# A change to a kernel

A Trainium2 kernel in raw Bass. Each change is traced through the code before it is run; then its result is given, and at the end why.

## The inputs

From the reference program:

~~~python
kernel_name = 'mk_flamingo_gated_d1_seqx_r4_5b3756'
~~~

The reference program's inputs, by name, type and shape:

~~~text
x: float32 [8, 256, 1024]
ctx_4096: float32 [8, 256, 1024]
g_xattn: float32 [1]
g_ffn: float32 [1]
L0_ffn_gate_w: float32 [2752, 1024]
L0_ffn_up_w: float32 [2752, 1024]
L0_ffn_down_w: float32 [1024, 2752]
L0_ffn_gate_w_scale: float32 []
L0_ffn_up_w_scale: float32 []
L0_ffn_down_w_scale: float32 []
L0_ffn_gate_in_scale: float32 []
L0_ffn_up_in_scale: float32 []
L0_ffn_down_in_scale: float32 []
~~~

## The kernel

This version passes the check below.

~~~python
from contextlib import ExitStack
import concourse.bass as bass
from concourse import mybir
P = 128
BATCH, SEQ, DIM, INNER = 8, 256, 1024, 2752
TT = SEQ // P
KD = DIM // P
HALVES = DIM // 512
PAIRS = -(-INNER // 256)
KI = 2 * PAIRS
TAIL = INNER - (PAIRS - 1) * 256
DTAIL = INNER - (KI - 1) * P
FULL = PAIRS - 1
EPS = 1e-5
FP8_MAX = 448.0
MIN_NORMAL = 2.0 ** -6
ROUND = 2.0 ** 20
SCORE_SCALE = float(SEQ) ** -0.5
def gated_xattn_ffn(nc, x, ctx, ctx_t, scalars, gate_main, gate_tail, up_main, up_tail,
                    down_main, down_tail, out):
    f32, bf16, u16 = mybir.dt.float32, mybir.dt.bfloat16, mybir.dt.uint16
    ALU, ACT, AX = mybir.AluOpType, mybir.ActivationFunctionType, mybir.AxisListType
    es = ExitStack()
    with es:
        def sb(name, shape, dt):
            return es.enter_context(nc.sbuf_tensor(name, shape, dt))
        def ps(name):
            return es.enter_context(nc.psum_tensor(name, [P, 512], f32))
        def sem(name):
            return es.enter_context(nc.semaphore(name))
        w_gate = sb("w_gate", [P, PAIRS, KD, 256], bf16)
        w_up = sb("w_up", [P, PAIRS, KD, 256], bf16)
        w_down = sb("w_down", [P, KI, DIM], bf16)
        hq = sb("hq", [P, KI, SEQ], bf16)
        qT = sb("qT", [P, 2, KD, SEQ], bf16)
        xs = [sb(f"x_row{i}", [P, TT, DIM], f32) for i in range(2)]
        ctx_sb = sb("ctx_sb", [P, TT, DIM], f32)
        ctxT = sb("ctxT", [P, KD, SEQ], f32)
        lnT = sb("lnT", [P, KD, SEQ], f32)
        probs = lnT[:, 0:TT, :]
        z = lnT[:, :, :].rearrange("p (s a) n -> p s (a n)", s=2)
        qrow = sb("qrow", [P, 2, DIM], bf16)
        stage = qrow[:, :, :].rearrange("p a n -> p (a n)").bitcast(f32).rearrange("p (s n) -> p s n", s=2)
        zmag = sb("zmag", [P, 2, DIM], bf16)
        act_sb = sb("act_sb", [P, 2, 512], f32)
        hmag = sb("hmag", [P, 2, 512], bf16)
        ident = sb("ident", [P, P], f32)
        ident_b = sb("ident_b", [P, P], bf16)
        sc = sb("sc", [P, 8], f32)
        fac = sb("fac", [P, 8], f32)
        stats = sb("stats", [P, TT, HALVES, 6], f32)
        mv = sb("mv", [P, TT, 2], f32)
        veps = sb("veps", [P, TT], f32)
        rstd = sb("rstd", [P, TT], f32)
        nhalf = sb("nhalf", [P, TT], f32)
        nm = sb("nm", [P, TT], f32)
        rs2 = sb("rs2", [P, 2, TT], f32)
        nm2 = sb("nm2", [P, 2, TT], f32)
        rs2r = sb("rs2r", [P, 2, TT], f32)
        nm2r = sb("nm2r", [P, 2, TT], f32)
        mx = sb("mx", [P, TT], f32)
        nmx = sb("nmx", [P, TT], f32)
        den = sb("den", [P, TT], f32)
        rden = sb("rden", [P, TT], f32)
        ps_gate = [ps("ps_gate0"), ps("ps_gate1")]
        ps_up = [ps("ps_up0"), ps("ps_up1")]
        ps_down = [ps("ps_down0"), ps("ps_down1")]
        ps_misc = [ps("ps_misc0"), ps("ps_misc1")]
        s_scal = sem("scalars_loaded")
        s_x = [[sem(f"x_loaded{i}_{t}") for t in range(TT)] for i in range(2)]
        s_ctx = sem("ctx_loaded")
        s_ctxt = sem("ctxT_loaded")
        s_wgu = [sem(f"gate_up_weights{p}") for p in range(PAIRS)]
        s_wd = [sem(f"down_weights{h}") for h in range(2)]
        s_store = [sem(f"out_stored{t}") for t in range(TT)]
        s_pad = sem("padding_zeroed")
        s_ident = sem("identity_zeroed")
        s_const = sem("constants_ready")
        s_tanh = sem("tanh_ready")
        s_fac = sem("factors_ready")
        s_var = sem("variance_ready")
        s_rstd = sem("rstd_ready")
        s_nm1 = sem("norm1_ready")
        s_staged = sem("ln_staged")
        s_lnx = sem("ln_transposed")
        s_lne = sem("lnT_written")
        s_score = sem("scores_done")
        s_max = sem("max_ready")
        s_exp = sem("exp_done")
        s_prob = sem("probs_ready")
        s_att = sem("attended")
        s_x1 = sem("x1_ready")
        s_nm2 = sem("norm2_ready")
        s_zmag = sem("scaled_z_ready")
        s_z = sem("z_ready")
        s_q = sem("q_ready")
        s_qx = sem("q_transposed")
        s_qe = sem("qT_written")
        s_gate = sem("gate_done")
        s_up = sem("up_done")
        s_silu = sem("silu_done")
        s_h = sem("hidden_made")
        s_hq = sem("hidden_quantised")
        s_down = sem("down_done")
        s_out = sem("out_ready")
        s_dve = sem("dve_chain")
        NG = TT * HALVES
        NJ = 2 * TT
        def first(b):
            return isinstance(b, int) and b == 0
        block = es.enter_context(nc.Block())
        @block.sync
        def _(sp):
            sp.dma_start(sc[:, :], scalars.to_broadcast([P, 8])).then_inc(s_scal, 16)
            def load_x(a, t, odd):
                sp.dma_start(xs[odd][:, t, :], x[bass.ds(a, 1), t * P:(t + 1) * P, :].rearrange("o p n -> p (o n)"))\
                    .then_inc(s_x[odd][t], 16)
            def load_ctxt(a):
                sp.dma_start(ctxT[:, :, :], ctx_t[bass.ds(a, 1), :, :, :].rearrange("o p k n -> p (o k) n"))\
                    .then_inc(s_ctxt, 16)
            def load_ctx(a):
                sp.dma_start(ctx_sb[:, :, :], ctx[bass.ds(a, 1), :, :].rearrange("o (t p) n -> p (o t) n", p=P))\
                    .then_inc(s_ctx, 16)
            def store(b, t, odd):
                sp.wait_ge(s_out, NG * b + HALVES * (t + 1))
                sp.dma_start(out[bass.ds(b, 1), t * P:(t + 1) * P, :].rearrange("o p n -> p (o n)"), xs[odd][:, t, :])\
                    .then_inc(s_store[t], 16)
            def row(b, odd, following):
                if following:
                    sp.wait_ge(s_score, b + 2)
                    load_ctxt(b + 2)
                    sp.wait_ge(s_att, NG * b + 2 * NG)
                    load_ctx(b + 2)
                for t in range(TT):
                    store(b, t, odd)
                    if following:
                        sp.wait_ge(s_store[t], 16 * b + 16)
                        load_x(b + 2, t, odd)
            for t in range(TT):
                load_x(0, t, 0)
            load_ctxt(0)
            load_ctx(0)
            for t in range(TT):
                load_x(1, t, 1)
            sp.wait_ge(s_score, 1)
            load_ctxt(1)
            sp.wait_ge(s_att, NG)
            load_ctx(1)
            with sp.Fori(0, BATCH - 3, 2) as b:
                row(b, 0, True)
                row(b + 1, 1, True)
            row(BATCH - 2, 0, False)
            row(BATCH - 1, 1, False)
            for t in range(TT):
                sp.wait_ge(s_store[t], 16 * BATCH)
        @block.gpsimd
        def _(pool):
            pool.memset(w_gate[:, FULL, :, TAIL:256], 0.0).then_inc(s_pad, 1)
            pool.memset(w_up[:, FULL, :, TAIL:256], 0.0).then_inc(s_pad, 1)
            pool.wait_ge(s_pad, 2)
            pool.memset(w_down[DTAIL:P, KI - 1, :], 0.0).then_inc(s_pad, 1)
            pool.wait_ge(s_pad, 3)
            pool.memset(nhalf[:, :], -0.5).then_inc(s_const, 1)
            pool.memset(ident[:, :], 0.0).then_inc(s_ident, 1)
            pool.memset(ident_b[:, :], 0.0).then_inc(s_ident, 1)
            pool.wait_ge(s_const, 1)
            pool.wait_ge(s_ident, 2)
            for m in (ident, ident_b):
                pool.affine_select(out=m[:, :], in_=m[:, :], compare_op=ALU.not_equal, fill=1.0,
                                   base=0, pattern=[[-1, P]], channel_multiplier=1).then_inc(s_const, 1)
            def inverse_root(n, t0, t1):
                pool.wait_ge(s_var, n + 1)
                pool.tensor_tensor(rstd[:, t0:t1], veps[:, t0:t1], nhalf[:, t0:t1], ALU.pow).then_inc(s_rstd, 1)
            def roots(a):
                for t in range(TT):
                    inverse_root(3 * a + t, t, t + 1)
                inverse_root(3 * a + TT, 0, TT)
            def load_pair(p):
                pool.dma_start(w_gate[:, p, :, :], gate_main[:, p, :, :]).then_inc(s_wgu[p], 16)
                pool.dma_start(w_up[:, p, :, :], up_main[:, p, :, :]).then_inc(s_wgu[p], 16)
            load_pair(0)
            load_pair(1)
            for t in range(TT):
                inverse_root(t, t, t + 1)
            for p in range(2, FULL):
                load_pair(p)
            pool.dma_start(w_gate[:, FULL, :, 0:TAIL], gate_tail).then_inc(s_wgu[FULL], 16)
            pool.dma_start(w_up[:, FULL, :, 0:TAIL], up_tail).then_inc(s_wgu[FULL], 16)
            inverse_root(TT, 0, TT)
            half = KI // 2
            pool.dma_start(w_down[:, 0:half, :], down_main[:, 0:half, :]).then_inc(s_wd[0], 16)
            pool.dma_start(w_down[:, half:KI - 1, :], down_main[:, half:KI - 1, :]).then_inc(s_wd[1], 16)
            pool.dma_start(w_down[0:DTAIL, KI - 1, :], down_tail).then_inc(s_wd[1], 16)
            with pool.Fori(1, BATCH) as a:
                roots(a)
        @block.scalar
        def _(act):
            act.wait_ge(s_scal, 16)
            act.activation(fac[:, 0:2], sc[:, 0:2], ACT.Tanh).then_inc(s_tanh, 1)
            def ln_stage(a, i, odd):
                t, h = divmod(i, HALVES)
                if h == 0:
                    act.wait_ge(s_nm1, TT * a + t + 1)
                if i >= 2:
                    act.wait_ge(s_lnx, NG * a + i - 1)
                act.activation(stage[:, i % 2, :], xs[odd][:, t, h * 512:(h + 1) * 512], ACT.Identity,
                               bias=nm[:, t:t + 1], scale=rstd[:, t:t + 1]).then_inc(s_staged, 1)
            def ln_evac(a, i):
                t, h = divmod(i, HALVES)
                act.wait_ge(s_lnx, NG * a + i + 1)
                act.activation(lnT[:, 4 * h:4 * h + 4, t * P:(t + 1) * P],
                               ps_misc[i % 2][:, :].rearrange("p (k n) -> p k n", n=P), ACT.Copy)\
                    .then_inc(s_lne, 1)
            def exps(a):
                act.wait_ge(s_max, a + 1)
                for t in range(TT):
                    e = act.activation(probs[:, t, :], ps_misc[0][:, t * SEQ:(t + 1) * SEQ], ACT.Exp,
                                       bias=nmx[:, t:t + 1], scale=SCORE_SCALE, accum_out=den[:, t:t + 1])
                e.then_inc(s_exp, 1)
            def make_z(a, j, odd):
                w, t = divmod(j, TT)
                if j == 0:
                    act.wait_ge(s_nm2, a + 1)
                if j >= 2:
                    act.wait_ge(s_q, NJ * a + j - 1)
                act.activation(zmag[:, j % 2, :], xs[odd][:, t, :], ACT.Identity,
                               bias=nm2r[:, w, t:t + 1], scale=rs2r[:, w, t:t + 1]).then_inc(s_zmag, 1)
                act.activation(z[:, j % 2, :], xs[odd][:, t, :], ACT.Identity,
                               bias=nm2[:, w, t:t + 1], scale=rs2[:, w, t:t + 1]).then_inc(s_z, 1)
            def q_evac(a, j):
                w, t = divmod(j, TT)
                act.wait_ge(s_qx, NJ * a + j + 1)
                act.activation(qT[:, w, :, t * P:(t + 1) * P],
                               ps_misc[(j + 1) % 2][:, :].bitcast(bf16).rearrange("p (k n) -> p k n", n=P), ACT.Copy)\
                    .then_inc(s_qe, 1)
            def silu(b, p):
                act.wait_ge(s_gate, PAIRS * b + p + 1)
                if p >= 2 or not first(b):
                    act.wait_ge(s_hq, PAIRS * b + p - 1)
                act.activation(act_sb[:, p % 2, :], ps_gate[p % 2][:, :], ACT.Silu,
                               scale=fac[:, 2:3]).then_inc(s_silu, 1)
            ln_stage(0, 0, 0)
            ln_stage(0, 1, 0)
            ln_evac(0, 0)
            ln_stage(0, 2, 0)
            ln_evac(0, 1)
            ln_stage(0, 3, 0)
            ln_evac(0, 2)
            ln_evac(0, 3)
            exps(0)
            make_z(0, 0, 0)
            make_z(0, 1, 0)
            make_z(0, 2, 0)
            q_evac(0, 0)
            make_z(0, 3, 0)
            for j in range(1, NJ):
                q_evac(0, j)
            act.wait_ge(s_fac, 1)
            def row(b, odd, following):
                a = b + 1
                for p in range(PAIRS):
                    if following:
                        if p == 1:
                            ln_stage(a, 0, 1 - odd)
                            ln_stage(a, 1, 1 - odd)
                        if p == 2:
                            ln_evac(a, 0)
                            ln_evac(a, 1)
                        if p == 3:
                            ln_stage(a, 2, 1 - odd)
                            ln_stage(a, 3, 1 - odd)
                        if p == 4:
                            ln_evac(a, 2)
                            ln_evac(a, 3)
                        if p == 5:
                            exps(a)
                        if p == 8:
                            make_z(a, 0, 1 - odd)
                        if p == 9:
                            make_z(a, 1, 1 - odd)
                    silu(b, p)
                if following:
                    make_z(a, 2, 1 - odd)
                    q_evac(a, 0)
                    make_z(a, 3, 1 - odd)
                    q_evac(a, 1)
                    q_evac(a, 2)
                    q_evac(a, 3)
            row(0, 0, True)
            with act.Fori(1, BATCH - 2, 2) as b:
                row(b, 1, True)
                row(b + 1, 0, True)
            row(BATCH - 1, 1, False)
        @block.tensor
        def _(pe):
            pe.wait_ge(s_const, 3)
            def ln_transposes(a, i):
                pe.wait_ge(s_staged, NG * a + i + 1)
                if i >= 2:
                    pe.wait_ge(s_lne, NG * a + i - 1)
                elif not first(a):
                    pe.wait_ge(s_qe, NJ * a)
                for k in range(4):
                    m = pe.transpose(ps_misc[i % 2][:, k * P:(k + 1) * P], stage[:, i % 2, k * P:(k + 1) * P],
                                     ident[:, :])
                m.then_inc(s_lnx, 1)
            def scores(a):
                pe.wait_ge(s_lne, NG * a + NG)
                pe.wait_ge(s_ctxt, 16 * a + 16)
                for t in range(TT):
                    for k in range(KD):
                        m = pe.matmul(ps_misc[0][:, t * SEQ:(t + 1) * SEQ], lnT[:, k, t * P:(t + 1) * P],
                                      ctxT[:, k, :], start=(k == 0), stop=(k == KD - 1))
                m.then_inc(s_score, 1)
            def attend(a, g):
                c, h = divmod(g, HALVES)
                if g == 0:
                    pe.wait_ge(s_prob, a + 1)
                    pe.wait_ge(s_ctx, 16 * a + 16)
                if g >= 2:
                    pe.wait_ge(s_x1, NG * a + g - 1)
                for t in range(TT):
                    m = pe.matmul(ps_misc[(g + 1) % 2][:, :], probs[:, t, c * P:(c + 1) * P],
                                  ctx_sb[:, t, h * 512:(h + 1) * 512], start=(t == 0), stop=(t == TT - 1))
                m.then_inc(s_att, 1)
            def q_transposes(a, j):
                pe.wait_ge(s_q, NJ * a + j + 1)
                if j >= 2:
                    pe.wait_ge(s_qe, NJ * a + j - 1)
                else:
                    pe.wait_ge(s_x1, NG * a + NG - 1 + j)
                for k in range(KD):
                    m = pe.transpose(ps_misc[(j + 1) % 2][:, :].bitcast(bf16)[:, k * P:(k + 1) * P],
                                     qrow[:, j % 2, k * P:(k + 1) * P], ident_b[:, :])
                m.then_inc(s_qx, 1)
            def product(b, p, w):
                if p == 0:
                    pe.wait_ge(s_qe, NJ * b + TT * (w + 1))
                if w == 0:
                    pe.wait_ge(s_wgu[p], 32)
                    if p >= 2 or not first(b):
                        pe.wait_ge(s_h, PAIRS * b + p - 1)
                wt, bank, done = ((w_gate, ps_gate, s_gate), (w_up, ps_up, s_up))[w]
                for i in range(2):
                    for k in range(KD):
                        m = pe.matmul(bank[p % 2][:, i * SEQ:(i + 1) * SEQ], wt[:, p, k, i * P:(i + 1) * P],
                                      qT[:, w, k, :], start=(k == 0), stop=(k == KD - 1))
                m.then_inc(done, 1)
            def down(b, g):
                t, h = divmod(g, HALVES)
                if g >= 2 or not first(b):
                    pe.wait_ge(s_out, NG * b + g - 1)
                for k in range(KI):
                    if g == 0 and k % 2 == 0:
                        pe.wait_ge(s_hq, PAIRS * b + k // 2 + 1)
                    if k == 0:
                        pe.wait_ge(s_wd[0], 16)
                    if k == KI // 2:
                        pe.wait_ge(s_wd[1], 32)
                    m = pe.matmul(ps_down[g % 2][:, :], hq[:, k, t * P:(t + 1) * P],
                                  w_down[:, k, h * 512:(h + 1) * 512], start=(k == 0), stop=(k == KI - 1))
                m.then_inc(s_down, 1)
            for i in range(NG):
                ln_transposes(0, i)
            scores(0)
            for g in range(NG):
                attend(0, g)
            for j in range(NJ):
                q_transposes(0, j)
            pe.wait_ge(s_pad, 3)
            def row(b, following):
                a = b + 1
                for p in range(PAIRS):
                    product(b, p, 0)
                    if following:
                        if p == 1:
                            ln_transposes(a, 0)
                            ln_transposes(a, 1)
                        if p == 4:
                            scores(a)
                        if p == 6:
                            attend(a, 2)
                            attend(a, 3)
                    product(b, p, 1)
                    if following:
                        if p == 3:
                            ln_transposes(a, 2)
                            ln_transposes(a, 3)
                        if p == 5:
                            attend(a, 0)
                            attend(a, 1)
                for g in range(NG):
                    down(b, g)
                    if following:
                        if g == 1:
                            q_transposes(a, 0)
                            q_transposes(a, 1)
                        if g == 2:
                            q_transposes(a, 2)
                if following:
                    q_transposes(a, 3)
            row(0, True)
            with pe.Fori(1, BATCH - 1) as b:
                row(b, True)
            row(BATCH - 1, False)
        @block.vector
        def _(dve):
            marks = [0]
            def mark(ins):
                marks[0] += 1
                ins.then_inc(s_dve, 1)
                return marks[0]
            def need(n):
                dve.wait_ge(s_dve, n)
            def fence():
                need(marks[0])
                dve.sem_clear(s_dve)
                marks[0] = 0
            dve.wait_ge(s_scal, 16)
            need(mark(dve.reciprocal(fac[:, 5:8], sc[:, 5:8])))
            dve.scalar_tensor_tensor(out=fac[:, 2:3], in0=sc[:, 2:3], scalar=-1.0, in1=sc[:, 5:6],
                                     op0=ALU.mult, op1=ALU.mult)
            need(mark(dve.scalar_tensor_tensor(out=fac[:, 3:4], in0=sc[:, 3:4], scalar=sc[:, 6:7], in1=fac[:, 7:8],
                                               op0=ALU.mult, op1=ALU.mult)))
            need(mark(dve.tensor_scalar(fac[:, 3:4], fac[:, 3:4], -1.0, None, ALU.mult)))
            dve.wait_ge(s_tanh, 1)
            dve.scalar_tensor_tensor(out=fac[:, 4:5], in0=sc[:, 4:5], scalar=sc[:, 7:8], in1=fac[:, 1:2],
                                     op0=ALU.mult, op1=ALU.mult).then_inc(s_fac, 1)
            dve.wait_ge(s_fac, 1)
            def tile_stats(t, h, odd):
                return mark(dve.bn_stats(stats[:, t, h, :], xs[odd][:, t, h * 512:(h + 1) * 512]))
            def aggregate(t):
                return mark(dve.bn_aggr(mv[:, t, :], stats[:, t, :, :].rearrange("p h s -> p (h s)")))
            def variance(t0, t1):
                dve.tensor_scalar(veps[:, t0:t1], mv[:, t0:t1, 1], EPS, None, ALU.add).then_inc(s_var, 1)
            def ln1_stats(a, t, odd):
                dve.wait_ge(s_x[odd][t], 8 * a + 16 - 8 * odd)
                for h in range(HALVES):
                    n = tile_stats(t, h, odd)
                need(n)
                need(aggregate(t))
                variance(t, t + 1)
            def norm1(a, t):
                dve.wait_ge(s_rstd, 3 * a + t + 1)
                dve.scalar_tensor_tensor(out=nm[:, t:t + 1], in0=mv[:, t:t + 1, 0], scalar=-1.0,
                                         in1=rstd[:, t:t + 1], op0=ALU.mult, op1=ALU.mult).then_inc(s_nm1, 1)
            def norm2(a):
                dve.wait_ge(s_rstd, 3 * a + TT + 1)
                for w in range(2):
                    n = mark(dve.tensor_scalar(rs2[:, w, :], rstd[:, :], fac[:, 5 + w:6 + w], None, ALU.mult))
                need(n)
                for w in range(2):
                    n = mark(dve.scalar_tensor_tensor(out=nm2[:, w, :], in0=mv[:, :, 0], scalar=-1.0,
                                                      in1=rs2[:, w, :], op0=ALU.mult, op1=ALU.mult))
                dve.tensor_scalar(rs2r[:, :, :], rs2[:, :, :], ROUND, None, ALU.mult)
                need(n)
                dve.tensor_scalar(nm2r[:, :, :], nm2[:, :, :], ROUND, None, ALU.mult).then_inc(s_nm2, 1)
            def maxima(a):
                dve.wait_ge(s_score, a + 1)
                need(mark(dve.reduce_max(mx[:, :], ps_misc[0][:, :].rearrange("p (t c) -> p t c", t=TT), AX.X)))
                dve.tensor_scalar(nmx[:, :], mx[:, :], -SCORE_SCALE, None, ALU.mult).then_inc(s_max, 1)
            def normalise(a):
                dve.wait_ge(s_exp, a + 1)
                need(mark(dve.reciprocal(rden[:, :], den[:, :])))
                for t in range(TT):
                    last = dve.tensor_scalar(probs[:, t, :], probs[:, t, :], rden[:, t:t + 1], None, ALU.mult)
                last.then_inc(s_prob, 1)
            def residual1(a, g, odd):
                c, h = divmod(g, HALVES)
                dve.wait_ge(s_att, NG * a + g + 1)
                at = xs[odd][:, c, h * 512:(h + 1) * 512]
                return dve.scalar_tensor_tensor(out=at, in0=ps_misc[(g + 1) % 2][:, :], scalar=fac[:, 0:1], in1=at,
                                                op0=ALU.mult, op1=ALU.add).then_inc(s_x1, 1)
            def attended(a, odd):
                n = [0] * TT
                for t in range(TT):
                    for h in range(HALVES):
                        residual1(a, t * HALVES + h, odd)
                    dve.wait_ge(s_x1, NG * a + HALVES * (t + 1))
                    for h in range(HALVES):
                        n[t] = tile_stats(t, h, odd)
                for t in range(TT):
                    need(n[t])
                    last = aggregate(t)
                need(last)
                variance(0, TT)
            at = {}
            def hidden_product(b, p):
                dve.wait_ge(s_silu, PAIRS * b + p + 1)
                dve.wait_ge(s_up, PAIRS * b + p + 1)
                v = act_sb[:, p % 2, :]
                dve.scalar_tensor_tensor(out=v, in0=ps_up[p % 2][:, :], scalar=fac[:, 3:4], in1=v,
                                         op0=ALU.mult, op1=ALU.mult).then_inc(s_h, 1)
            def hidden_exponent(b, p):
                dve.wait_ge(s_h, PAIRS * b + p + 1)
                high = act_sb[:, p % 2, :].bitcast(u16).rearrange("p (n two) -> p n two", two=2)[:, :, 1]
                at["exponent"] = mark(dve.tensor_scalar(hmag[:, p % 2, :].bitcast(u16), high, 0x7F80, 0x0040,
                                                        ALU.bitwise_and, ALU.bitwise_or))
            def hidden_range(p):
                need(at["exponent"])
                m = hmag[:, p % 2, :]
                at["magnitude"] = mark(dve.tensor_scalar(m, m, 1.5 * MIN_NORMAL, 1.5 * 2.0 ** 8, ALU.max, ALU.min))
            def hidden_add(p):
                need(at["magnitude"])
                v = act_sb[:, p % 2, :]
                at["sum"] = mark(dve.scalar_tensor_tensor(out=v, in0=hmag[:, p % 2, :], scalar=ROUND, in1=v,
                                                          op0=ALU.mult, op1=ALU.add))
            def hq_pair(p):
                return hq[:, 2 * p:2 * p + 2, :].rearrange("p a n -> p (a n)")
            def hidden_subtract(b, p):
                if p == 0 and not first(b):
                    dve.wait_ge(s_down, NG * b)
                need(at["sum"])
                at["rounded"] = mark(dve.scalar_tensor_tensor(out=hq_pair(p), in0=hmag[:, p % 2, :], scalar=-ROUND,
                                                              in1=act_sb[:, p % 2, :], op0=ALU.mult, op1=ALU.add))
            def hidden_clip(p):
                need(at["rounded"])
                dve.tensor_scalar(hq_pair(p), hq_pair(p), FP8_MAX, -FP8_MAX, ALU.min, ALU.max).then_inc(s_hq, 1)
            row_at = {}
            def row_exponent(a, j):
                dve.wait_ge(s_zmag, NJ * a + j + 1)
                m = zmag[:, j % 2, :].bitcast(u16)
                row_at["exponent", j] = mark(dve.tensor_scalar(m, m, 0x7F80, 0x0040, ALU.bitwise_and, ALU.bitwise_or))
            def row_add(a, j):
                dve.wait_ge(s_z, NJ * a + j + 1)
                need(row_at["exponent", j])
                v = z[:, j % 2, :]
                row_at["sum", j] = mark(dve.scalar_tensor_tensor(
                    out=v, in0=zmag[:, j % 2, :], scalar=1.5 * MIN_NORMAL * ROUND, in1=v, op0=ALU.max, op1=ALU.add))
            def row_subtract(a, j):
                if j >= 2:
                    dve.wait_ge(s_qx, NJ * a + j - 1)
                need(row_at["sum", j])
                row_at["rounded", j] = mark(dve.scalar_tensor_tensor(
                    out=qrow[:, j % 2, :], in0=zmag[:, j % 2, :], scalar=1.5 * MIN_NORMAL * ROUND, in1=z[:, j % 2, :],
                    op0=ALU.max, op1=ALU.subtract))
            def row_clip(j):
                need(row_at["rounded", j])
                dve.tensor_scalar(qrow[:, j % 2, :], qrow[:, j % 2, :], FP8_MAX, -FP8_MAX, ALU.min, ALU.max)\
                    .then_inc(s_q, 1)
            def residual2(b, g, odd):
                t, h = divmod(g, HALVES)
                dve.wait_ge(s_down, NG * b + g + 1)
                at = xs[odd][:, t, h * 512:(h + 1) * 512]
                dve.scalar_tensor_tensor(out=at, in0=ps_down[g % 2][:, :], scalar=fac[:, 4:5], in1=at,
                                         op0=ALU.mult, op1=ALU.add).then_inc(s_out, 1)
            for t in range(TT):
                ln1_stats(0, t, 0)
            for t in range(TT):
                norm1(0, t)
            maxima(0)
            normalise(0)
            attended(0, 0)
            norm2(0)
            row_exponent(0, 0)
            row_add(0, 0)
            row_exponent(0, 1)
            row_subtract(0, 0)
            row_add(0, 1)
            row_clip(0)
            row_subtract(0, 1)
            row_exponent(0, 2)
            row_clip(1)
            row_add(0, 2)
            row_exponent(0, 3)
            row_subtract(0, 2)
            row_add(0, 3)
            row_clip(2)
            row_subtract(0, 3)
            row_clip(3)
            def row(b, odd, following):
                fence()
                a = b + 1
                for p in range(PAIRS):
                    if following:
                        if p == 0:
                            ln1_stats(a, 0, 1 - odd)
                            norm1(a, 0)
                        if p == 4:
                            maxima(a)
                        if p == 6:
                            attended(a, 1 - odd)
                    hidden_product(b, p)
                    if p >= 1:
                        hidden_subtract(b, p - 1)
                    hidden_exponent(b, p)
                    if p >= 1:
                        hidden_clip(p - 1)
                    hidden_range(p)
                    if following:
                        if p == 1:
                            ln1_stats(a, 1, 1 - odd)
                        if p == 2:
                            norm1(a, 1)
                        if p == 6:
                            norm2(a)
                        if p == 4:
                            normalise(a)
                        if p == 8:
                            row_exponent(a, 0)
                        if p == 9:
                            row_add(a, 0)
                        if p == 10:
                            row_exponent(a, 1)
                    hidden_add(p)
                    if following and p == 9:
                        row_subtract(a, 0)
                if following:
                    row_clip(0)
                hidden_subtract(b, PAIRS - 1)
                hidden_clip(PAIRS - 1)
                if following:
                    row_add(a, 1)
                    row_subtract(a, 1)
                    row_exponent(a, 2)
                    row_clip(1)
                residual2(b, 0, odd)
                if following:
                    row_add(a, 2)
                    row_exponent(a, 3)
                    row_subtract(a, 2)
                residual2(b, 1, odd)
                if following:
                    row_add(a, 3)
                    row_clip(2)
                    row_subtract(a, 3)
                    row_clip(3)
                residual2(b, 2, odd)
                residual2(b, 3, odd)
            row(0, 0, True)
            with dve.Fori(1, BATCH - 2, 2) as b:
                row(b, 1, True)
                row(b + 1, 0, True)
            row(BATCH - 1, 1, False)
def kernel(x, ctx_4096, g_xattn, g_ffn, L0_ffn_gate_w, L0_ffn_up_w, L0_ffn_down_w, L0_ffn_gate_w_scale,
           L0_ffn_up_w_scale, L0_ffn_down_w_scale, L0_ffn_gate_in_scale, L0_ffn_up_in_scale, L0_ffn_down_in_scale):
    import numpy as np
    import concourse.bacc as bacc
    from concourse.bass_utils import run_bass_kernel_spmd
    def up_pairs(w):
        w = np.asarray(w)
        main = w[:FULL * 256].reshape(FULL, 256, KD, P).transpose(3, 0, 2, 1)
        tail = w[FULL * 256:].reshape(TAIL, KD, P).transpose(2, 1, 0)
        return np.ascontiguousarray(main), np.ascontiguousarray(tail)
    gate_main, gate_tail = up_pairs(L0_ffn_gate_w)
    up_main, up_tail = up_pairs(L0_ffn_up_w)
    down = np.asarray(L0_ffn_down_w)
    down_main = np.ascontiguousarray(down[:, :(KI - 1) * P].reshape(DIM, KI - 1, P).transpose(2, 1, 0))
    down_tail = np.ascontiguousarray(down[:, (KI - 1) * P:].transpose(1, 0))
    ctx = np.ascontiguousarray(np.asarray(ctx_4096))
    ctx_t = np.ascontiguousarray(ctx.reshape(BATCH, SEQ, KD, P).transpose(0, 3, 2, 1))
    scalars = np.concatenate([np.asarray(s).reshape(1, 1) for s in (
        g_xattn, g_ffn, L0_ffn_gate_w_scale, L0_ffn_up_w_scale, L0_ffn_down_w_scale,
        L0_ffn_gate_in_scale, L0_ffn_up_in_scale, L0_ffn_down_in_scale)], axis=1)
    nc = bacc.Bacc("TRN2", target_bir_lowering=False, num_devices=1)
    arrays, args = {}, []
    for name, a in (("x", np.ascontiguousarray(np.asarray(x))), ("ctx", ctx), ("ctx_t", ctx_t), ("scalars", scalars),
                    ("gate_main", gate_main), ("gate_tail", gate_tail), ("up_main", up_main),
                    ("up_tail", up_tail), ("down_main", down_main), ("down_tail", down_tail)):
        arrays[name] = a
        args.append(nc.dram_tensor(name, a.shape, mybir.dt.from_np(a.dtype), kind="ExternalInput").ap())
    args.append(nc.dram_tensor("out", (BATCH, SEQ, DIM), mybir.dt.float32, kind="ExternalOutput").ap())
    gated_xattn_ffn(nc, *args)
    r = run_bass_kernel_spmd(nc, [arrays], core_ids=[0])
    return r.results[0]["out"]
~~~

## The check

Each version is built for the chip and then run in the instruction-level simulator with its race detector on. The run must end, and the outputs must be finite and agree with the reference within bounds. A version can fail by a data race, a semaphore race, a deadlock, NaN or inf, wrong values, a read of memory that it has not written, or a refusal by the build. The simulator fills memory that was never written with NaN and refuses most reads of bytes that still belong to an earlier tile.

## Change 1, to the kernel above

~~~diff
--- before.py
+++ after.py
@@ -37,7 +37,7 @@
         ctx_sb = sb("ctx_sb", [P, TT, DIM], f32)
         ctxT = sb("ctxT", [P, KD, SEQ], f32)
         lnT = sb("lnT", [P, KD, SEQ], f32)
-        probs = lnT[:, 0:TT, :]
+        probs = lnT[:, KD - TT:KD, :]
         z = lnT[:, :, :].rearrange("p (s a) n -> p s (a n)", s=2)
         qrow = sb("qrow", [P, 2, DIM], bf16)
         stage = qrow[:, :, :].rearrange("p a n -> p (a n)").bitcast(f32).rearrange("p (s n) -> p s n", s=2)
@@ -54,10 +54,10 @@
         rstd = sb("rstd", [P, TT], f32)
         nhalf = sb("nhalf", [P, TT], f32)
         nm = sb("nm", [P, TT], f32)
-        rs2 = sb("rs2", [P, 2, TT], f32)
-        nm2 = sb("nm2", [P, 2, TT], f32)
-        rs2r = sb("rs2r", [P, 2, TT], f32)
-        nm2r = sb("nm2r", [P, 2, TT], f32)
+        rs2 = sb("rs2", [P, TT, 2], f32)
+        nm2 = sb("nm2", [P, TT, 2], f32)
+        rs2r = sb("rs2r", [P, TT, 2], f32)
+        nm2r = sb("nm2r", [P, TT, 2], f32)
         mx = sb("mx", [P, TT], f32)
         nmx = sb("nmx", [P, TT], f32)
         den = sb("den", [P, TT], f32)
@@ -168,31 +168,30 @@
             for m in (ident, ident_b):
                 pool.affine_select(out=m[:, :], in_=m[:, :], compare_op=ALU.not_equal, fill=1.0,
                                    base=0, pattern=[[-1, P]], channel_multiplier=1).then_inc(s_const, 1)
-            def inverse_root(n, t0, t1):
+            def inverse_root(n, t):
                 pool.wait_ge(s_var, n + 1)
-                pool.tensor_tensor(rstd[:, t0:t1], veps[:, t0:t1], nhalf[:, t0:t1], ALU.pow).then_inc(s_rstd, 1)
-            def roots(a):
-                for t in range(TT):
-                    inverse_root(3 * a + t, t, t + 1)
-                inverse_root(3 * a + TT, 0, TT)
+                pool.tensor_tensor(rstd[:, t:t + 1], veps[:, t:t + 1], nhalf[:, t:t + 1], ALU.pow)\
+                    .then_inc(s_rstd, 1)
             def load_pair(p):
                 pool.dma_start(w_gate[:, p, :, :], gate_main[:, p, :, :]).then_inc(s_wgu[p], 16)
                 pool.dma_start(w_up[:, p, :, :], up_main[:, p, :, :]).then_inc(s_wgu[p], 16)
             load_pair(0)
             load_pair(1)
             for t in range(TT):
-                inverse_root(t, t, t + 1)
+                inverse_root(t, t)
             for p in range(2, FULL):
                 load_pair(p)
             pool.dma_start(w_gate[:, FULL, :, 0:TAIL], gate_tail).then_inc(s_wgu[FULL], 16)
             pool.dma_start(w_up[:, FULL, :, 0:TAIL], up_tail).then_inc(s_wgu[FULL], 16)
-            inverse_root(TT, 0, TT)
+            for t in range(TT):
+                inverse_root(TT + t, t)
             half = KI // 2
             pool.dma_start(w_down[:, 0:half, :], down_main[:, 0:half, :]).then_inc(s_wd[0], 16)
             pool.dma_start(w_down[:, half:KI - 1, :], down_main[:, half:KI - 1, :]).then_inc(s_wd[1], 16)
             pool.dma_start(w_down[0:DTAIL, KI - 1, :], down_tail).then_inc(s_wd[1], 16)
             with pool.Fori(1, BATCH) as a:
-                roots(a)
+                for n in range(2 * TT):
+                    inverse_root(2 * TT * a + n, n % TT)
         @block.scalar
         def _(act):
             act.wait_ge(s_scal, 16)
@@ -219,14 +218,14 @@
                 e.then_inc(s_exp, 1)
             def make_z(a, j, odd):
                 w, t = divmod(j, TT)
-                if j == 0:
-                    act.wait_ge(s_nm2, a + 1)
+                if w == 0:
+                    act.wait_ge(s_nm2, TT * a + t + 1)
                 if j >= 2:
                     act.wait_ge(s_q, NJ * a + j - 1)
                 act.activation(zmag[:, j % 2, :], xs[odd][:, t, :], ACT.Identity,
-                               bias=nm2r[:, w, t:t + 1], scale=rs2r[:, w, t:t + 1]).then_inc(s_zmag, 1)
+                               bias=nm2r[:, t, w:w + 1], scale=rs2r[:, t, w:w + 1]).then_inc(s_zmag, 1)
                 act.activation(z[:, j % 2, :], xs[odd][:, t, :], ACT.Identity,
-                               bias=nm2[:, w, t:t + 1], scale=rs2[:, w, t:t + 1]).then_inc(s_z, 1)
+                               bias=nm2[:, t, w:w + 1], scale=rs2[:, t, w:w + 1]).then_inc(s_z, 1)
             def q_evac(a, j):
                 w, t = divmod(j, TT)
                 act.wait_ge(s_qx, NJ * a + j + 1)
@@ -253,8 +252,7 @@
             make_z(0, 2, 0)
             q_evac(0, 0)
             make_z(0, 3, 0)
-            for j in range(1, NJ):
-                q_evac(0, j)
+            q_evac(0, 1)
             act.wait_ge(s_fac, 1)
             def row(b, odd, following):
                 a = b + 1
@@ -279,10 +277,13 @@
                         if p == 9:
                             make_z(a, 1, 1 - odd)
                     silu(b, p)
+                    if p == 0 and first(b):
+                        q_evac(b, 2)
+                        q_evac(b, 3)
                 if following:
                     make_z(a, 2, 1 - odd)
+                    make_z(a, 3, 1 - odd)
                     q_evac(a, 0)
-                    make_z(a, 3, 1 - odd)
                     q_evac(a, 1)
                     q_evac(a, 2)
                     q_evac(a, 3)
@@ -346,32 +347,36 @@
                         m = pe.matmul(bank[p % 2][:, i * SEQ:(i + 1) * SEQ], wt[:, p, k, i * P:(i + 1) * P],
                                       qT[:, w, k, :], start=(k == 0), stop=(k == KD - 1))
                 m.then_inc(done, 1)
-            def down(b, g):
+            def down(b, g, k0, k1):
                 t, h = divmod(g, HALVES)
-                if g >= 2 or not first(b):
+                if k0 == 0 and (g >= 2 or not first(b)):
                     pe.wait_ge(s_out, NG * b + g - 1)
-                for k in range(KI):
+                for k in range(k0, k1):
                     if g == 0 and k % 2 == 0:
                         pe.wait_ge(s_hq, PAIRS * b + k // 2 + 1)
-                    if k == 0:
+                    if g == 0 and k == 0:
                         pe.wait_ge(s_wd[0], 16)
-                    if k == KI // 2:
+                    if g == 0 and k == KI // 2:
                         pe.wait_ge(s_wd[1], 32)
                     m = pe.matmul(ps_down[g % 2][:, :], hq[:, k, t * P:(t + 1) * P],
                                   w_down[:, k, h * 512:(h + 1) * 512], start=(k == 0), stop=(k == KI - 1))
-                m.then_inc(s_down, 1)
+                if k1 == KI:
+                    m.then_inc(s_down, 1)
             for i in range(NG):
                 ln_transposes(0, i)
             scores(0)
             for g in range(NG):
                 attend(0, g)
-            for j in range(NJ):
-                q_transposes(0, j)
+            q_transposes(0, 0)
+            q_transposes(0, 1)
             pe.wait_ge(s_pad, 3)
             def row(b, following):
                 a = b + 1
                 for p in range(PAIRS):
                     product(b, p, 0)
+                    if p == 0 and first(b):
+                        q_transposes(b, 2)
+                        q_transposes(b, 3)
                     if following:
                         if p == 1:
                             ln_transposes(a, 0)
@@ -389,14 +394,17 @@
                         if p == 5:
                             attend(a, 0)
                             attend(a, 1)
-                for g in range(NG):
-                    down(b, g)
-                    if following:
-                        if g == 1:
-                            q_transposes(a, 0)
-                            q_transposes(a, 1)
-                        if g == 2:
-                            q_transposes(a, 2)
+                down(b, 0, 0, KI - 2)
+                down(b, 1, 0, KI // 2)
+                down(b, 0, KI - 2, KI)
+                down(b, 1, KI // 2, KI)
+                if following:
+                    q_transposes(a, 0)
+                    q_transposes(a, 1)
+                down(b, 2, 0, KI)
+                if following:
+                    q_transposes(a, 2)
+                down(b, 3, 0, KI)
                 if following:
                     q_transposes(a, 3)
             row(0, True)
@@ -431,30 +439,27 @@
                 return mark(dve.bn_stats(stats[:, t, h, :], xs[odd][:, t, h * 512:(h + 1) * 512]))
             def aggregate(t):
                 return mark(dve.bn_aggr(mv[:, t, :], stats[:, t, :, :].rearrange("p h s -> p (h s)")))
-            def variance(t0, t1):
-                dve.tensor_scalar(veps[:, t0:t1], mv[:, t0:t1, 1], EPS, None, ALU.add).then_inc(s_var, 1)
+            def variance(t):
+                dve.tensor_scalar(veps[:, t:t + 1], mv[:, t:t + 1, 1], EPS, None, ALU.add).then_inc(s_var, 1)
             def ln1_stats(a, t, odd):
                 dve.wait_ge(s_x[odd][t], 8 * a + 16 - 8 * odd)
                 for h in range(HALVES):
                     n = tile_stats(t, h, odd)
                 need(n)
                 need(aggregate(t))
-                variance(t, t + 1)
+                variance(t)
             def norm1(a, t):
-                dve.wait_ge(s_rstd, 3 * a + t + 1)
+                dve.wait_ge(s_rstd, 2 * TT * a + t + 1)
                 dve.scalar_tensor_tensor(out=nm[:, t:t + 1], in0=mv[:, t:t + 1, 0], scalar=-1.0,
                                          in1=rstd[:, t:t + 1], op0=ALU.mult, op1=ALU.mult).then_inc(s_nm1, 1)
-            def norm2(a):
-                dve.wait_ge(s_rstd, 3 * a + TT + 1)
-                for w in range(2):
-                    n = mark(dve.tensor_scalar(rs2[:, w, :], rstd[:, :], fac[:, 5 + w:6 + w], None, ALU.mult))
+            def norm2(a, t):
+                dve.wait_ge(s_rstd, 2 * TT * a + TT + t + 1)
+                n = mark(dve.tensor_scalar(rs2[:, t, :], fac[:, 5:7], rstd[:, t:t + 1], None, ALU.mult))
                 need(n)
-                for w in range(2):
-                    n = mark(dve.scalar_tensor_tensor(out=nm2[:, w, :], in0=mv[:, :, 0], scalar=-1.0,
-                                                      in1=rs2[:, w, :], op0=ALU.mult, op1=ALU.mult))
-                dve.tensor_scalar(rs2r[:, :, :], rs2[:, :, :], ROUND, None, ALU.mult)
+                n = mark(dve.tensor_scalar(nm2[:, t, :], rs2[:, t, :], mv[:, t:t + 1, 0], -1.0, ALU.mult, ALU.mult))
+                dve.tensor_scalar(rs2r[:, t, :], rs2[:, t, :], ROUND, None, ALU.mult)
                 need(n)
-                dve.tensor_scalar(nm2r[:, :, :], nm2[:, :, :], ROUND, None, ALU.mult).then_inc(s_nm2, 1)
+                dve.tensor_scalar(nm2r[:, t, :], nm2[:, t, :], ROUND, None, ALU.mult).then_inc(s_nm2, 1)
             def maxima(a):
                 dve.wait_ge(s_score, a + 1)
                 need(mark(dve.reduce_max(mx[:, :], ps_misc[0][:, :].rearrange("p (t c) -> p t c", t=TT), AX.X)))
@@ -471,19 +476,15 @@
                 at = xs[odd][:, c, h * 512:(h + 1) * 512]
                 return dve.scalar_tensor_tensor(out=at, in0=ps_misc[(g + 1) % 2][:, :], scalar=fac[:, 0:1], in1=at,
                                                 op0=ALU.mult, op1=ALU.add).then_inc(s_x1, 1)
-            def attended(a, odd):
-                n = [0] * TT
-                for t in range(TT):
-                    for h in range(HALVES):
-                        residual1(a, t * HALVES + h, odd)
-                    dve.wait_ge(s_x1, NG * a + HALVES * (t + 1))
-                    for h in range(HALVES):
-                        n[t] = tile_stats(t, h, odd)
-                for t in range(TT):
-                    need(n[t])
-                    last = aggregate(t)
-                need(last)
-                variance(0, TT)
+            def attended(a, t, odd):
+                for h in range(HALVES):
+                    residual1(a, t * HALVES + h, odd)
+                dve.wait_ge(s_x1, NG * a + HALVES * (t + 1))
+                for h in range(HALVES):
+                    n = tile_stats(t, h, odd)
+                need(n)
+                need(aggregate(t))
+                variance(t)
             at = {}
             def hidden_product(b, p):
                 dve.wait_ge(s_silu, PAIRS * b + p + 1)
@@ -550,8 +551,10 @@
                 norm1(0, t)
             maxima(0)
             normalise(0)
-            attended(0, 0)
-            norm2(0)
+            attended(0, 0, 0)
+            norm2(0, 0)
+            attended(0, 1, 0)
+            norm2(0, 1)
             row_exponent(0, 0)
             row_add(0, 0)
             row_exponent(0, 1)
@@ -579,8 +582,11 @@
                         if p == 4:
                             maxima(a)
                         if p == 6:
-                            attended(a, 1 - odd)
+                            for t in range(TT):
+                                attended(a, t, 1 - odd)
                     hidden_product(b, p)
+                    if following and p == 2:
+                        norm1(a, 1)
                     if p >= 1:
                         hidden_subtract(b, p - 1)
                     hidden_exponent(b, p)
@@ -590,10 +596,9 @@
                     if following:
                         if p == 1:
                             ln1_stats(a, 1, 1 - odd)
-                        if p == 2:
-                            norm1(a, 1)
                         if p == 6:
-                            norm2(a)
+                            for t in range(TT):
+                                norm2(a, t)
                         if p == 4:
                             normalise(a)
                         if p == 8:
~~~

### Trace

**Step 1: the hunks.**
- `probs` moves from `lnT[:, 0:2, :]` to `lnT[:, 6:8, :]`.
- `rs2`, `nm2`, `rs2r`, `nm2r` change from [P, w, t] to [P, t, w].
- Pool: `inverse_root(n, t)` takes one column, with four roots per row instead of three (`s_var`, `s_rstd`).
- Scalar: `make_z` waits `s_nm2` at `TT*a+t+1` for w == 0. `q_evac(0,2)` and `q_evac(0,3)` move behind `silu(0,0)`. `make_z(a,3)` now precedes `q_evac(a,0)`.
- Tensor: `down` is split by k; the `s_wd` waits occur for g == 0 only. `q_transposes(0,2)` and `(0,3)` move behind `product(0,0,0)`.
- Vector: `variance`, `norm2` and `attended` work per t. `norm1(a,1)` moves behind `hidden_product(b,2)`.

**Step 2: does the new `probs` place collide with lnT or z?** `z` views lnT as two slots: slot 0 is rows 0..3, slot 1 is rows 4..7. `exps` writes rows 6..7 only after `s_max`, which follows `s_score`, so the PE has finished reading lnT. `make_z(a,0)` now starts at `s_nm2 >= 2a+1`, in the prologue after `attended(0,0)` alone. In the prologue `attend(0,2)` and `attend(0,3)` may then still be reading `probs`. They read rows 6..7, whereas `z[:, 0, :]` writes rows 0..3: disjoint. Slot 1 is written by `make_z(a,1)`, which waits `2a+2`. That follows `attended(a,1)`, which waited `s_att >= 4a+4`. The two edits fit together.

**Step 3: does early `make_z(0,0)` read a finished x?** It reads `xs[0][:, 0, :]`. `residual1` g = 0, 1 write that tile, and DVE waits `s_x1 >= 2` before the statistics and thus before `s_nm2`. Meanwhile `residual1` g = 2, 3 write tile 1. Disjoint again.

**Step 4: counts of `s_var`, `s_rstd`, `s_nm2`.** Row 0: `ln1_stats` t = 0, 1 give `s_var` 1, 2; `attended` gives 3, 4. Pool waits 1, 2, then `inverse_root(2,0)` 3 and `inverse_root(3,1)` 4. Row a: pool's n runs 4a..4a+3 with columns 0,1,0,1; for a = 7, waits 29..32. `norm1` waits `4a+t+1`, `norm2` waits `4a+2+t+1`; at a = 7, 29, 30, 31, 32. `s_nm2` gains two per row, matching `TT*a+t+1`. The w = 1 passes follow w = 0 passes on the same queue.

**Step 5: could pool and DVE block each other in the prologue?** `norm2(0,0)` waits `s_rstd >= 3`, which needs only `s_var >= 3` from `attended(0,0)`. The intervening pool DMAs carry no waits. Then `attended(0,1)` gives 4. In a row both `attended` calls precede both `norm2` calls, also consistent. Is a column overwritten early? Column t of `veps` is rewritten by `attended` after `norm1` waited on its root. `rstd[t]` is rewritten by pool only after `s_att` progress, which follows `ln_stage` through `s_staged`, `s_lnx`, `s_lne`, `s_score`. For the following row, `norm2(a,t)` comes before the DVE instruction that raises the next `s_var`, and the DVE queue is strict FIFO.

**Step 6: new operands of `norm2`.** `rs2[:, t, :]` is [P,2] from `fac[:, 5:7]`, with pointer scalar `rstd[:, t:t+1]`. Columns 5 and 6 are the gate and up input reciprocals, the old `5+w`. `nm2` multiplies by pointer `mv[:, t:t+1, 0]` ([P,1], f32) and the immediate -1.0. The Trainium skill's vector page allows [P,1] scalars at their own dtype. The read of `rs2` follows `need(n)`; `nm2r` follows `need(n)` of `nm2`. `rs2r` has no mark of its own, but it precedes `nm2r` on the FIFO, with a semaphore wait between. `mv` was fenced by `need(aggregate(t))`. `make_z` indexes `[:, t, w:w+1]`, matching the layout.

**Step 7: the moved first-row transposes.** PE: `q_transposes(0,0)`, `(0,1)`, then `product(0,0,0)` waiting `s_qe >= 2`. ACT: `q_evac(0,0)`, `(0,1)` raise it to 2; `silu(0,0)` waits `s_gate >= 1`, supplied by that product. PE then runs `q_transposes(0,2)`, bank 1, with `s_qe >= 1`, and `(0,3)`, bank 0, with `s_qe >= 2`. ACT evacuates both after `silu(0,0)`; `product(0,0,1)` waits `s_qe >= 4`. No cycle. DVE's prologue needs `s_qx` 1 and 2 only, which PE supplies before the product. `qT[:, 1]` is written after `product(0,0,0)` has read `qT[:, 0]`, and the two are disjoint.

**Step 8: does `ln_stage(1,0)` overwrite `qrow` while it is being transposed?** `stage` aliases `qrow`. ACT reaches p == 1 only after `q_evac(0,3)` waited `s_qx >= 4`, so all transposes are complete. `ln_transposes(1,0)` and `(1,1)` wait `s_qe >= 4`, so both misc banks are free. `first(b)` is false for loop variables and for 7, so the block is emitted once.

**Step 9: `make_z(a,3)` before `q_evac(a,0)`.** It waits `s_q >= 4a+2`, from `row_clip(1)`. On DVE that lies behind `row_exponent(a,2)`, which waits `s_zmag >= 4a+3` from `make_z(a,2)`, earlier on ACT. Nothing there needs `q_evac(a,0)`; `row_subtract(a,1)` has no `s_qx` wait. `row_clip(1)` follows `need(row_at["rounded", 1])`, so slot 1 of `z` and `zmag` has been read. Afterwards `q_transposes(a,2)` gets `s_qe >= 4a+1`.

**Step 10: split `down`.** KI = 22. Calls: g=0 k 0..19; g=1 k 0..10; g=0 k 20..21; g=1 k 11..21. The groups use separate banks, so a start in one leaves the other's written bits alone, per the Trainium skill on PSUM zero regions. `s_hq` waits: k = 18 gives `11b+10`, covering hq 0..19; g=1's first part reads 0..10. k = 20 waits `11b+11` before g=1 reads 20, 21. `s_wd[0]` is awaited at k = 0 and `s_wd[1]` at k = 11, both before any g=1 use of those weights. Bank reuse: g=0 waits `s_out >= 4b-1`, g=1 `4b`, g=2 `4b+1`, g=3 `4b+2`; each covers the same bank's last residual. `s_down` rises in order 0, 1, 2, 3.

**Step 11: row-end cycle?** DVE `residual2(b,0)` needs `4b+1`; `row_subtract(a,2)` needs `s_qx >= 4a+1`, issued after both first downs, neither of which needs a current residual. `down(b,2)` needs `residual2(b,0)`, already passed. `q_transposes(a,2)` needs `row_clip(2)`, behind `residual2(b,1)`, whose `s_down` is 4b+2: available. It closes.

**Step 12: `norm1(a,1)` earlier.** It needs `ln1_stats(a,1)` at p == 1 and a pool root; neither depends on later DVE work. `fence` still waits for every mark of the row before clearing `s_dve`.

**Step 13: weighing.** No fault was found. The riskiest new access is the prologue's `z[:, 0, :]` write beside `attend(0,2)` and `attend(0,3)`; `probs = lnT[:, KD - TT:KD, :]` closes it. The forecast is that the version passes.

Verdict before the run: it passes the check (chance of passing: 94 in 100).

### Result

The version passed the check.

## Why change 1 passed

A near version failed with a data race:

~~~text
RaceCondition: Single-core race (core 0)
WRITE(lnT) without proper synchronization with prior op READ(lnT) which is PE instruction #39, but this WRITE is only synchronized with PE instructions through #36.
Prior Instruction I-683 :  PE Matmult wait:S[x1_ready]>=2 out=[dt.float32@ps_misc0_set:[[512, 128], [1, 512]]] in=[dt.float32@ctx_sb_set+512:[[2048, 128], [1, 512]], dt.float32@lnT_set+128:[[2048, 128], [1, 128]]] start_tensor_calc=True stop_tensor_calc=False tile_size=(128, 128) tile_position=(0, 0) 
[cut]
~~~

From that version to this one:

~~~diff
--- before.py
+++ after.py
@@ -38,5 +38,5 @@
         ctxT = sb("ctxT", [P, KD, SEQ], f32)
         lnT = sb("lnT", [P, KD, SEQ], f32)
-        probs = lnT[:, 0:TT, :]
+        probs = lnT[:, KD - TT:KD, :]
         z = lnT[:, :, :].rearrange("p (s a) n -> p s (a n)", s=2)
         qrow = sb("qrow", [P, 2, DIM], bf16)
~~~

The place most easily broken is the first slot of `z` beside the tail of `attend`. In the prologue `norm2(0, 0)` now runs after `attended(0, 0, 0)` alone. That has waited only `s_att >= 2`, and `make_z(0, 0, 0)` starts at `s_nm2 >= 1`. The PE may still be running `attend(0, 2)` and `attend(0, 3)`, which read `probs`. The write to `z[:, 0, :]` covers rows 0 to 3 of `lnT`. With `probs = lnT[:, KD - TT:KD, :]` the reads lie in rows 6 and 7, so nothing overlaps. Rows 4 to 7 are written by `make_z(0, 1, 0)`, which waits `s_nm2 >= 2`, behind a `residual1` wait of `s_att >= 4`.

The near version had `lnT[:, 0:TT, :]`. Its message names a matmul that waits `x1_ready>=2`, writes `ps_misc0` and reads `lnT_set+128` and `ctx_sb_set+512`. That is `attend(0, 3)` at t = 0, with c = 1 and h = 1. The writer is not named; likely it is the `z` activation of `make_z(0, 0, 0)`. In the kernel before the change, rows 0 and 1 were safe because one `norm2(0)` followed all four `s_att` waits.

The rule comes from the code and the message: in SBUF, one engine's write needs a wait that covers another engine's earlier reads of the same bytes, or it needs other bytes.

On a chip. No chip run of this version is shown, and a pass in the simulator leaves that open.

The trace in hindsight. The forecast was right. Step 2 decided it: it set `s_nm2 >= 2a+1` against `attend(0,2)` and `attend(0,3)` still in flight, and closed it by rows 6..7 against rows 0..3. The near run confirms that this overlap was real in the prologue. Recounted and correct are pool waits 29..32 at a = 7, `s_hq` at `11b+10` and `11b+11`, the `s_out` thresholds `4b-1` to `4b+2`, and the `s_qe` and `s_qx` counts of the moved transposes. The pass also agrees with steps 7, 9 and 11, which found no cycle in the reordered queues. No step rested on left-out lines.

To carry over. When a whole-row signal is split per tile so that a consumer starts earlier, list the reads that the old signal also covered, and check that the consumer's first write, through any aliased view, touches none of their bytes.
